# A change to a kernel

A Trainium2 kernel in Tile. Each change is traced through the code before it is run; then its result is given, and at the end why.

## The inputs

From the reference program:

~~~python
kernel_name = 'mk_conv_preact_d4_conv_nhwc192_a2f46e'
~~~

The reference program's inputs, by name, type and shape:

~~~text
x: float32 [8, 56, 56, 192]
L0_conv_p_w: float32 [576, 192]
L0_conv_p_b: float32 [576]
L0_conv_q_w: float32 [576, 192]
L0_conv_q_b: float32 [576]
L0_conv_v_w: float32 [576, 192]
L0_conv_v_b: float32 [576]
L0_conv_o_w: float32 [192, 576]
L0_conv_o_b: float32 [192]
L0_conv_slope: float32 [1, 576]
L0_conv_t1_w0: float32 [32, 1]
L0_conv_t1_b0: float32 [32]
L0_conv_t1_ws: float32 [3, 32, 32]
L0_conv_t1_bs: float32 [3, 32]
L0_conv_t1_wo: float32 [576, 32]
L0_conv_t1_bo: float32 [576]
L0_conv_t2_w0: float32 [32, 1]
L0_conv_t2_b0: float32 [32]
L0_conv_t2_ws: float32 [3, 32, 32]
L0_conv_t2_bs: float32 [3, 32]
L0_conv_t2_wo: float32 [576, 32]
L0_conv_t2_bo: float32 [576]
L1_conv_Wv: float32 [192, 192]
L1_conv_Wa: float32 [192, 486]
L1_conv_ba: float32 [486]
L1_conv_Wp: float32 [192, 192]
L1_conv_bp: float32 [192]
L2_conv_W_uv: float32 [192, 896]
L2_conv_b_uv: float32 [896]
L2_conv_gq_g: float32 [128]
L2_conv_gq_b: float32 [128]
L2_conv_gk_g: float32 [128]
L2_conv_gk_b: float32 [128]
L2_conv_lq_g: float32 [128]
L2_conv_lq_b: float32 [128]
L2_conv_lk_g: float32 [128]
L2_conv_lk_b: float32 [128]
L2_conv_rel_bias: float32 [225]
L2_conv_W_proj: float32 [384, 192]
L2_conv_b_proj: float32 [192]
L3_conv_A: float32 [192, 192]
L3_conv_Bv: float32 [192]
L3_conv_Cv: float32 [192]
L3_conv_Dv: float32 [192]
L3_conv_res_scale: float32 [1]
~~~

## The kernel

This version passes the check below. Parts that the changes do not touch are left out, as marked.

~~~python
from contextlib import ExitStack
import numpy as np
import concourse.bass as bass
import concourse.tile as tile
from concourse import mybir
F32 = mybir.dt.float32
AF = mybir.ActivationFunctionType
ALU = mybir.AluOpType
AX = mybir.AxisListType
PSUM = bass.MemoryType.PSUM
DRAM = bass.MemoryType.DRAM
C = 192
CP = 96
H = 56
HW = H * H
EPS = 1e-5
class Ctx:
    def __init__(self, tc):
        self.tc, self.nc, self.n = tc, tc.nc, 0
    def tile(self, pool, shape, tag, bufs=None):
        self.n += 1
        kw = {} if bufs is None else {"bufs": bufs}
        return pool.tile(list(shape), F32, tag=tag, name=f"{tag}_{self.n}", **kw)
def dma_queue(nc, i):
    return (nc.sync, nc.scalar)[i % 2]
class GroupNorm:
    def __init__(self, cx, es, gmat):
        self.cx = cx
        nc = cx.nc
        pool = es.enter_context(cx.tc.tile_pool(name="gn_c", bufs=1))
        self.g = cx.tile(pool, [CP, CP], "gmat")
        nc.sync.dma_start(self.g, gmat)
        self.eps = cx.tile(pool, [CP, 1], "eps")
        nc.vector.memset(self.eps, EPS)
        self.small = es.enter_context(cx.tc.tile_pool(name="gn_s", bufs=2))
    def __call__(self, xt, psum, tag="gn"):
        cx, nc = self.cx, self.cx.nc
        rstd = cx.tile(self.small, [CP, 2], "rstd")
        nbias = cx.tile(self.small, [CP, 2], "nbias")
        st = cx.tile(self.small, [CP, 2, 7, 6], "st")
        mv = cx.tile(self.small, [CP, 2, 2], "mv")
        for k in range(2):
            for j in range(7):
                nc.vector.bn_stats(st[:, k, j, :], xt[:, k, j * 448 : (j + 1) * 448])
            nc.vector.bn_aggr(mv[:, k, :], st[:, k, :, :].rearrange("p a b -> p (a b)"))
        mean = cx.tile(self.small, [CP, 2], "mean")
        nc.vector.tensor_copy(mean, mv[:, :, 0])
        gm = cx.tile(psum, [CP, 2], tag)
        nc.tensor.matmul(gm, self.g, mean, start=True, stop=True)
        gms = cx.tile(self.small, [CP, 2], "gms")
        nc.vector.tensor_copy(gms, gm)
        dev = cx.tile(self.small, [CP, 2], "dev")
        nc.vector.tensor_tensor(dev, mean, gms, ALU.subtract)
        nc.vector.tensor_tensor(dev, dev, dev, ALU.mult)
        nc.vector.tensor_tensor(dev, dev, mv[:, :, 1], ALU.add)
        gv = cx.tile(psum, [CP, 2], tag)
        nc.tensor.matmul(gv, self.g, dev, start=True, stop=True)
        sd = cx.tile(self.small, [CP, 2], "sd")
        nc.scalar.activation(sd, gv, AF.Sqrt, bias=self.eps)
        nc.vector.reciprocal(rstd, sd)
        nc.vector.scalar_tensor_tensor(nbias, gms, -1.0, rstd, ALU.mult, ALU.mult)
# ... lines 62 to 261 stand in the diff
    v[111] = 0.0
# ... lines 263 to 280 stand in the diff
            f"{t}_w0": i[f"{p}{t}_w0"].reshape(32, 1),
            f"{t}_b0": i[f"{p}{t}_b0"].reshape(32, 1),
# ... lines 283 to 289 stand in the diff
    return bass.AP(ap.tensor, ap.offset, [list(ap.ap[0]), *(list(d) for d in dims)])
def layer1(cx, xin, xout, w, consts):
    tc, nc = cx.tc, cx.nc
    B = len(xin)
    HD, KK, HEADS = 32, 9, 6
    N = 28
    NX = 14
    NG = 8
    NT, NR = 7, 4
    TW = NR * N
    NP = NX * KK
    W1 = H + 1
    HK = HEADS * KK
    scale = 0.25 * HD ** (-0.5)
    with ExitStack() as es:
        gn = GroupNorm(cx, es, consts["gmat"])
        cp = es.enter_context(tc.tile_pool(name="l1c", bufs=1))
        dp = es.enter_context(tc.tile_pool(name="l1d", bufs=3, space=DRAM))
        wv = cx.tile(cp, [CP, 2, C], "wv")
        nc.sync.dma_start(wv, w["Wv"].rearrange("(k p) c -> p k c", p=CP))
        wa = cx.tile(cp, [CP + 1, 2, KK * HK], "wa")
        nc.scalar.dma_start(wa[0:CP], w["Wa"].rearrange("(k p) c -> p k c", p=CP))
        nc.scalar.dma_start(wa[CP : CP + 1, 0], w["ba"])
        wp = cx.tile(cp, [CP, 2, C], "wp")
        nc.sync.dma_start(wp, w["Wp"].rearrange("(k p) c -> p k c", p=CP))
        bp = cx.tile(cp, [CP, 2], "bp")
        nc.scalar.dma_start(bp, w["bp"])
        xcs = [cx.tile(cp, [CP, 2, 2 * NR, N, KK], f"xc{i}") for i in range(2)]
        for xc in xcs:
            nc.vector.memset(xc[:, :, :, 0, :], 0.0)
        pools = [cx.tile(cp, [CP + 1, 2, 2 * NR, N], f"pool{i}") for i in range(2)]
        for pool4 in pools:
            nc.vector.memset(pool4[CP : CP + 1, 0], 4.0)
        bds = [cx.tile(cp, [NP, NG, NX, HK], f"bd{i}") for i in range(2)]
        for bd in bds:
            nc.gpsimd.memset(bd, 0.0)
        xp = es.enter_context(tc.tile_pool(name="l1x", bufs=2))
        wk = es.enter_context(tc.tile_pool(name="l1w", bufs=2))
        ps = es.enter_context(tc.tile_pool(name="l1p", bufs=2, space=PSUM))
        def load(b):
            xt = cx.tile(xp, [CP, 2, HW], "xt")
            for k in range(2):
                nc.sync.dma_start(xt[:, k], xin[b][:, k])
            return xt
        def patches(c):
            b, t0, nt, _ = chunks[c]
            xc, pool4 = xcs[c % 2], pools[c % 2]
            xt, (rstd, nbias) = xts[b], norms[b]
            y0, ny = NR * t0, NR * nt
            if t0 == 0:
                nc.gpsimd.memset(xc[:, :, 0, :, 0:3], 0.0)
            for k in range(2):
                s, o = rstd[:, k : k + 1], nbias[:, k : k + 1]
                v = xt[:, k].rearrange("p (y x) -> p y x", x=H)
                for q in range(KK):
                    i, j = divmod(q, 3)
# ... lines 346 to 348 left out
                    src = v[:, row : row + 2 * (ny - ry) - 1 : 2, x0 : x0 + 2 * (N - rx) - 1 : 2]
                    dst = xc[:, k, ry:ny, rx:, q]
                    if k == 0:
                        nc.scalar.activation(dst, src, AF.Identity, bias=o, scale=s)
                    else:
                        affine(nc.vector, dst, src, s, o)
                acc = pool4[0:CP, k, 0:ny]
                p = [xc[:, k, 0:ny, :, q] for q in (4, 5, 7, 8)]
                nc.gpsimd.tensor_tensor(acc, p[0], p[1], ALU.add)
                nc.gpsimd.tensor_tensor(acc, acc, p[2], ALU.add)
                nc.gpsimd.tensor_tensor(acc, acc, p[3], ALU.add)
        def attention(n):
            c, r0 = place[n]
            pool4 = pools[c % 2]
            pa = cx.tile(ps, [TW, HK, KK], "b")
            for k in range(2):
                nk = CP + 1 - k
                nc.tensor.matmul(
                    pa,
                    pool4[0:nk, k, r0 : r0 + NR, :],
                    wa[0:nk, k, :],
# ... lines 370 to 372 left out
            shape = [TW, HK, KK]
            top = cx.tile(wk, [TW, HK], "top")
            nc.vector.tensor_reduce(top, pa, AX.X, ALU.max)
            at = cx.tile(wk, shape, "at")
            nc.vector.tensor_tensor(at, pa, top.unsqueeze(2).to_broadcast(shape), ALU.subtract)
            nc.scalar.activation(at, at, AF.Exp, scale=scale)
            den = cx.tile(wk, [TW, HK], "den")
            nc.vector.tensor_reduce(den, at, AX.X, ALU.add)
            nc.vector.reciprocal(den, den)
            aq = cx.tile(wk, [TW, KK, HK], "aq")
            nc.vector.tensor_tensor(
                aq.rearrange("n q f -> n f q"), at, den.unsqueeze(2).to_broadcast(shape), ALU.mult
            )
            ad = cx.tile(dp, [TW, KK, HK], "ad")
            nc.sync.dma_start(ad, aq)
            return ad
        def spread(n, ad):
            bd = bds[n % 2]
            av = ad.rearrange("(g x) q f -> x q g f", x=NX)
            for x in range(NX):
                nc.sync.dma_start(bd[x * KK : (x + 1) * KK, :, x, :], av[x])
        def values(n):
            c, r0 = place[n]
            xc = xcs[c % 2]
            v = cx.tile(wk, [NP, NG, C], "v")
            for r in range(NR):
                pv = cx.tile(ps, [NP, 2, C], "v")
                for u in range(2):
                    for k in range(2):
                        nc.tensor.matmul(
                            pv[:, u, :],
                            xc[:, k, r0 + r, u * NX : (u + 1) * NX, :],
# ... lines 405 to 408 left out
                nc.scalar.copy(v[:, 2 * r : 2 * r + 2, :], pv)
            return v
        def attend(n, v, before):
            bd = bds[n % 2]
            now = [cx.tile(ps, [CP, 8, W1], f"y{c}") for c in range(2)]
            for g in range(NG):
                r, half = divmod(g, 2)
                x0 = N * half
                parts = []
                if r:
                    parts.append((now, 2 * r - 1, 0, 3))
                else:
                    parts.append((now, 0, 1, 2))
                    if before is not None:
                        parts.append((before, 7, 0, 1))
                for banks, row, i0, ni in parts:
                    for c in range(2):
                        for j0, nj in ((0, 2), (2, 1)):
                            for u in range(3):
                                h = 3 * c + u
                                rows = slice(u * HD, (u + 1) * HD)
                                nc.tensor.matmul(
                                    sub(banks[c][rows, row, x0 + j0 :], (2, NX), (W1, ni), (1, nj)),
                                    v[:, g, h * HD : (h + 1) * HD],
                                    sub(bd[:, g, 0, h * KK + 3 * i0 + j0 :], (HK, NX), (3, ni), (1, nj)),
                                    start=(g == 0 and banks is now and j0 == 0),
                                    stop=True,
                                    skip_group_check=True,
                                )
            return now
        def fold(xt, t, banks):
            ys = cx.tile(wk, [CP, 2, 8, H], "ys")
            for c in range(2):
                nc.scalar.copy(ys[:, c], banks[c][:, :, 1:])
            for m in range(2):
                pf = cx.tile(ps, [CP, 8 * H], "b")
                for k in range(2):
                    nc.tensor.matmul(
                        pf, wp[:, k, m * CP : (m + 1) * CP], ys[:, k], start=(k == 0), stop=(k == 1)
                    )
                xv = xt[:, m, t * 8 * H : (t + 1) * 8 * H]
                nc.vector.scalar_tensor_tensor(xv, pf, bp[:, m : m + 1], xv, ALU.add, ALU.add)
        def store(b, xt):
# ... lines 452 to 467 left out
        banks = None
        for n, (b, t) in enumerate(strips):
# ... lines 470 to 483 left out
            banks = now
# ... lines 485 to 497 left out
def layer2(cx, xin, xout, w, consts):
    tc, nc = cx.tc, cx.nc
    B = len(xin)
    E, S, WT = 384, 128, 64
    NCH = (HW + 127) // 128
    UNITS = [(4 * u, min(4, NCH - 4 * u)) for u in range((NCH + 3) // 4)]
    with ExitStack() as es:
        gn = GroupNorm(cx, es, consts["gmat"])
        cp = es.enter_context(tc.tile_pool(name="l2c", bufs=1))
        dp = es.enter_context(tc.tile_pool(name="l2d", bufs=1, space=DRAM))
# ... lines 508 to 510 left out
        def load(pool, b):
            xt = cx.tile(pool, [CP, 2, HW], "xt")
            for k in range(2):
                nc.sync.dma_start(xt[:, k], xin[b][:, k])
            return xt
        def normalize(b, xt, xw):
            for k in range(2):
                s, o = norms[:, b, 0, k : k + 1], norms[:, b, 1, k : k + 1]
                for r in range(7):
                    src = xt[:, k, r * 448 : (r + 1) * 448].rearrange("p (i v j) -> p v i j", i=8, j=8)
                    dst = xw[0:CP, k, r * 448 : (r + 1) * 448].rearrange("p (v i j) -> p v i j", i=8, j=8)
                    if r % 2:
                        nc.scalar.activation(dst, src, AF.Identity, bias=o, scale=s)
                    else:
                        affine(nc.vector, dst, src, s, o)
        with ExitStack() as ps1:
            c1 = ps1.enter_context(tc.tile_pool(name="l2c1", bufs=1))
            xp = ps1.enter_context(tc.tile_pool(name="l2x1", bufs=2))
            wk = ps1.enter_context(tc.tile_pool(name="l2w1", bufs=3))
            psa = ps1.enter_context(tc.tile_pool(name="l2a1", bufs=3, space=PSUM))
            psk = ps1.enter_context(tc.tile_pool(name="l2k1", bufs=1, space=PSUM))
# ... lines 532 to 602 left out
        c2 = es.enter_context(tc.tile_pool(name="l2c2", bufs=1))
        psb = es.enter_context(tc.tile_pool(name="l2b", bufs=8, space=PSUM))
# ... lines 605 to 614 left out
        bias = cx.tile(c2, [128, WT], "bias")
# ... lines 616 to 624 left out
        tables = []
        with tc.tile_pool(name="l2t", bufs=1) as tp:
# ... lines 627 to 643 left out
        xp = es.enter_context(tc.tile_pool(name="l2x", bufs=2))
        wp = es.enter_context(tc.tile_pool(name="l2xw", bufs=1))
        wk = es.enter_context(tc.tile_pool(name="l2w", bufs=2))
        n_unit = 0
        xt = load(xp, 0)
# ... lines 649 to 777 left out
def layer3(cx, xin, xout, w, consts):
    tc, nc = cx.tc, cx.nc
    B = len(xin)
    G = 2 if B % 2 == 0 else 1
    NS = G * H + G
    with ExitStack() as es:
        gn = GroupNorm(cx, es, consts["gmat"])
        cp = es.enter_context(tc.tile_pool(name="l3c", bufs=1))
# ... lines 786 to 793 left out
        bv, cv = vec[:, 0, :], vec[:, 1, :]
        xp = es.enter_context(tc.tile_pool(name="l3x", bufs=2))
        hp = es.enter_context(tc.tile_pool(name="l3h", bufs=1))
        wk = es.enter_context(tc.tile_pool(name="l3w", bufs=2))
        psc = es.enter_context(tc.tile_pool(name="l3p", bufs=3, space=PSUM))
        psg = es.enter_context(tc.tile_pool(name="l3g", bufs=2, space=PSUM))
        def load(g):
            xt = cx.tile(xp, [CP, 2, G, HW], "xt")
            for i in range(G):
                for k in range(2):
                    nc.sync.dma_start(xt[:, k, i], xin[g * G + i][:, k])
            return xt
# ... lines 806 to 829 left out
        def step(h, t):
            ps = cx.tile(psc, [CP, 2, NS], "h")
            for m in range(2):
                for k in range(2):
                    nc.tensor.matmul(
                        ps[:, m, :],
                        am[:, k, m * CP : (m + 1) * CP],
                        h[:, k, t - 1, :],
                        start=(k == 0),
                        stop=(k == 1),
                    )
            nc.vector.tensor_tensor(h[:, :, t, :], ps, h[:, :, t, :], ALU.add)
# ... lines 842 to 857 left out
        xt = load(0)
        for g in range(B // G):
            nxt = load(g + 1) if g + 1 < B // G else None
            hh = cx.tile(hp, [CP, 2, H, NS], "hh")
# ... lines 862 to 877 left out
    cx = Ctx(tc)
    B = d["x"].shape[0]
    with ExitStack() as es:
        dp = es.enter_context(tc.tile_pool(name="mid", bufs=1, space=DRAM))
# ... lines 882 to 884 left out
        ims.append([out[b] for b in range(B)])
# ... lines 886 to 892 left out
    B = x.shape[0]
# ... lines 894 to 915 left out
~~~

## The check

Each version is built for the chip and then run in the instruction-level simulator with its race detector on. The run must end, and the outputs must be finite and agree with the reference within bounds. A version can fail by a data race, a semaphore race, a deadlock, NaN or inf, wrong values, a read of memory that it has not written, or a refusal by the build. The simulator fills memory that was never written with NaN and refuses most reads of bytes that still belong to an earlier tile. Tile gives a tile its slot at its first write; tiles of one tag take their slots in the order in which the code first writes them, while other ready work may be reordered; a deadlock over slots is found when the kernel is built. The race detector takes semaphore waits and drains, with what follows from them, as order. Queue order serves between TensorE's matmuls and transposes, except in the row-tile case below; on another engine it does not order a compute instruction's write after an earlier compute instruction's read, whatever the distance. It also counts as data races, when nothing orders them, two engines on one PSUM bank and 32-partition quadrant, reads included; two matmuls from different row tiles of one tiling mode into one bank and quadrant; and two Pool instructions in which different Q7 cores both read or both write the same 16 partitions, the cores being counted from each operand's start partition. A wait on an engine's compute instruction covers its earlier compute instructions. Most reads of SBUF or PSUM bytes last written under another tensor's name are refused, padding included.

## Change 1, to the kernel above

~~~diff
--- before.py
+++ after.py
@@ -62,200 +62,485 @@
         return rstd, nbias
 def affine(eng, out, in_, scale, bias):
     eng.tensor_scalar(out, in_, scale, bias, ALU.mult, ALU.add)
+CA, CB = 128, 64
+HH, HQ = H // 2, HW // 2
+def image_dma(queue, dram, xa, xb, store=False):
+    parts = [(xa[0:CP], dram[:, 0]), (xa[CP:CA], dram[0 : CA - CP, 1])]
+    for h in range(2):
+        parts.append((xb[h * CB : (h + 1) * CB], dram[CA - CP :, 1, h * HQ : (h + 1) * HQ]))
+    for s, d in parts:
+        if store:
+            queue.dma_start(d, s)
+        else:
+            queue.dma_start(s, d)
+def sub(ap, *dims):
+    return bass.AP(ap.tensor, ap.offset, [list(ap.ap[0]), *(list(d) for d in dims)])
+class GroupNormSplit:
+    def __init__(self, cx, es, gmat):
+        self.cx = cx
+        nc = cx.nc
+        pool = es.enter_context(cx.tc.tile_pool(name="gs_c", bufs=1))
+        self.g = cx.tile(pool, [128, 2, 2, 128], "gmat")
+        nc.sync.dma_start(self.g, gmat)
+        self.eps = cx.tile(pool, [128, 1], "eps")
+        nc.vector.memset(self.eps, EPS)
+        self.small = es.enter_context(cx.tc.tile_pool(name="gs_s", bufs=2))
+    def spread(self, psum, tag, v):
+        nc = self.cx.nc
+        ps = self.cx.tile(psum, [128, 2], tag)
+        for m in range(2):
+            for k in range(2):
+                nc.tensor.matmul(
+                    ps[:, m : m + 1], self.g[:, k, m, :], v[:, k : k + 1], start=(k == 0), stop=(k == 1)
+                )
+        return ps
+    def __call__(self, xa, xb, psum, tag):
+        cx, nc = self.cx, self.cx.nc
+        mv = cx.tile(self.small, [128, 2, 2], "mv")
+        for k, (x, n) in enumerate(((xa, 7), (xb, 4))):
+            st = cx.tile(self.small, [128, n, 6], f"st{k}")
+            w = x.shape[-1] // n
+            for j in range(n):
+                nc.vector.bn_stats(st[:, j, :], x[:, j * w : (j + 1) * w])
+            nc.vector.bn_aggr(mv[:, k, :], st.rearrange("p a b -> p (a b)"))
+        mean = cx.tile(self.small, [128, 2], "mean")
+        nc.vector.tensor_copy(mean, mv[:, :, 0])
+        gms = cx.tile(self.small, [128, 2], "gms")
+        nc.vector.tensor_copy(gms, self.spread(psum, tag, mean))
+        dev = cx.tile(self.small, [128, 2], "dev")
+        nc.vector.tensor_tensor(dev, mean, gms, ALU.subtract)
+        nc.vector.tensor_tensor(dev, dev, dev, ALU.mult)
+        nc.vector.tensor_tensor(dev, dev, mv[:, :, 1], ALU.add)
+        sd = cx.tile(self.small, [128, 2], "sd")
+        nc.scalar.activation(sd, self.spread(psum, tag, dev), AF.Sqrt, bias=self.eps)
+        rstd = cx.tile(self.small, [128, 2], "rstd")
+        nc.vector.reciprocal(rstd, sd)
+        nbias = cx.tile(self.small, [128, 2], "nbias")
+        nc.vector.scalar_tensor_tensor(nbias, gms, -1.0, rstd, ALU.mult, ALU.mult)
+        return rstd, nbias
 def layer0(cx, xin, xout, w, consts):
     tc, nc = cx.tc, cx.nc
     B = len(xin)
-    D1, NDC = 576, 6
+    NS, DS = 9, 64
+    NC = 5
     NP = 112
+    T2, T1 = slice(0, H), slice(64, 64 + H)
     with ExitStack() as es:
-        gn = GroupNorm(cx, es, consts["gmat"])
+        gn = GroupNormSplit(cx, es, w["gmat"])
         cp = es.enter_context(tc.tile_pool(name="l0c", bufs=1))
         dp = es.enter_context(tc.tile_pool(name="l0d", bufs=1, space=DRAM))
-        ident = cx.tile(cp, [H, H], "ident")
-        nc.sync.dma_start(ident, consts["ident"][0:H, 0:H])
-        toep = []
+        np_ = es.enter_context(tc.tile_pool(name="l0n", bufs=2))
+        wk = es.enter_context(tc.tile_pool(name="l0w", bufs=2))
+        ps1 = es.enter_context(tc.tile_pool(name="l0a", bufs=4, space=PSUM))
+        ps2 = es.enter_context(tc.tile_pool(name="l0b", bufs=2, space=PSUM))
+        def load_raw(b):
+            xa, xb = cx.tile(np_, [CA, HW], "xa"), cx.tile(np_, [128, HQ], "xb")
+            image_dma(nc.sync, xin[b], xa, xb)
+            return xa, xb
+        first = load_raw(0)
+        ident = cx.tile(cp, [128, 128], "ident")
+        nc.sync.dma_start(ident, consts["ident"])
+        wqv = [cx.tile(cp, [128, 9, 128], f"wqv{k}") for k in range(2)]
+        wp = [cx.tile(cp, [128, NC, 128], f"wp{k}") for k in range(2)]
+        for k in range(2):
+            nc.scalar.dma_start(wqv[k], w[f"w_qv{k}"])
+        bqv = cx.tile(cp, [128, 9], "bqv")
+        nc.scalar.dma_start(bqv, w["b_qv"])
+        eds = []
         with ExitStack() as pes:
             pp = pes.enter_context(tc.tile_pool(name="l0p", bufs=1))
-            pps = pes.enter_context(tc.tile_pool(name="l0pp", bufs=2, space=PSUM))
             rpe = cx.tile(pp, [32, NP], "rpe")
             nc.sync.dma_start(rpe, consts["rpe"])
-            sl = cx.tile(pp, [CP, NDC], "sl")
+            sl = cx.tile(pp, [DS, NS], "sl")
             nc.sync.dma_start(sl, w["slope"])
             nc.vector.tensor_scalar(sl, sl, 0.0, 1.0, ALU.max, ALU.min)
             nc.vector.tensor_scalar(sl, sl, 1.0 - 0.95, 0.95, ALU.mult, ALU.add)
-            decay = cx.tile(pp, [CP, NDC, NP], "decay")
+            decay = cx.tile(pp, [DS, NP, NS], "decay")
             nc.vector.memset(decay, 1.0)
-            nc.vector.tensor_copy(decay[:, :, 56], sl)
-            nc.vector.tensor_copy(decay[:, :, 54], sl)
+            nc.vector.tensor_copy(decay[:, 56, :], sl)
+            nc.vector.tensor_copy(decay[:, 54, :], sl)
             n = 1
             while n < 55:
                 m = min(n, 55 - n)
-                for dc in range(NDC):
-                    by = decay[:, dc, 55 + n : 56 + n]
-                    nc.vector.tensor_scalar(
-                        decay[:, dc, 56 + n : 56 + n + m], decay[:, dc, 56 : 56 + m], by, None, ALU.mult
-                    )
-                    nc.vector.tensor_scalar(
-                        decay[:, dc, 55 - n - m : 55 - n], decay[:, dc, 55 - m : 55], by, None, ALU.mult
-                    )
+                by = decay[:, 55 + n : 56 + n, :].to_broadcast([DS, m, NS])
+                nc.vector.tensor_tensor(
+                    decay[:, 56 + n : 56 + n + m, :], decay[:, 56 : 56 + m, :], by, ALU.mult
+                )
+                nc.vector.tensor_tensor(
+                    decay[:, 55 - n - m : 55 - n, :], decay[:, 55 - m : 55, :], by, ALU.mult
+                )
                 n += m
             for t in (1, 2):
-                w0 = cx.tile(pp, [32, 1], f"w0{t}")
-                b0 = cx.tile(pp, [32, 1], f"b0{t}")
-                ws = cx.tile(pp, [32, 3, 32], f"ws{t}")
-                bs = cx.tile(pp, [32, 3], f"bs{t}")
-                wo = cx.tile(pp, [32, D1], f"wo{t}")
-                bo = cx.tile(pp, [CP, NDC], f"bo{t}")
+                w0 = cx.tile(pp, [32, 1], "mw0")
+                b0 = cx.tile(pp, [32, 1], "mb0")
+                ws = cx.tile(pp, [32, 3, 32], "mws")
+                bs = cx.tile(pp, [32, 3], "mbs")
+                wo = cx.tile(pp, [32, NS * DS], "mwo")
+                bo = cx.tile(pp, [DS, NS], "mbo")
                 for i, (dst, name) in enumerate(
                     ((w0, "w0"), (b0, "b0"), (ws, "ws"), (bs, "bs"), (wo, "wo"), (bo, "bo"))
                 ):
                     dma_queue(nc, i).dma_start(dst, w[f"t{t}_{name}"])
-                hh = cx.tile(pp, [32, NP], f"h{t}", bufs=2)
+                hh = cx.tile(pp, [32, NP], "mh", bufs=2)
                 affine(nc.vector, hh, rpe, w0, b0)
                 nc.vector.tensor_scalar(hh, hh, 0.0, None, ALU.max)
                 for i in range(3):
-                    ps = cx.tile(pps, [32, NP], "mlp")
+                    ps = cx.tile(ps1, [32, NP], "b")
                     nc.tensor.matmul(ps, ws[:, i, :], hh, start=True, stop=True)
-                    hh = cx.tile(pp, [32, NP], f"h{t}", bufs=2)
+                    hh = cx.tile(pp, [32, NP], "mh", bufs=2)
                     nc.vector.tensor_scalar(hh, ps, bs[:, i : i + 1], 0.0, ALU.add, ALU.max)
-                e = cx.tile(pp, [CP, NDC, NP], f"e{t}")
-                for dc in range(NDC):
-                    ps = cx.tile(pps, [CP, NP], "mlpo")
-                    nc.tensor.matmul(ps, wo[:, dc * CP : (dc + 1) * CP], hh, start=True, stop=True)
+                e = cx.tile(pp, [DS, NS, NP], f"e{t}")
+                for s in range(NS):
+                    ps = cx.tile(ps1, [DS, NP], "b")
+                    nc.tensor.matmul(ps, wo[:, s * DS : (s + 1) * DS], hh, start=True, stop=True)
                     nc.vector.scalar_tensor_tensor(
-                        e[:, dc, :], ps, bo[:, dc : dc + 1], decay[:, dc, :], ALU.add, ALU.mult
+                        e[:, s, :], ps, bo[:, s : s + 1], decay[:, :, s], ALU.add, ALU.mult
                     )
-                ed = cx.tile(dp, [CP, NDC, NP], f"ed{t}")
-                nc.sync.dma_start(ed, e)
-                tx = cx.tile(dp, [H, NDC, CP, H], f"tx{t}")
-                for j in range(H):
-                    dma_queue(nc, j).dma_start(
-                        tx[j], ed[:, :, 55 - j : 111 - j].rearrange("p k i -> k p i")
+                ed = cx.tile(dp, [NS * DS + 1, NP], f"ed{t}")
+                nc.sync.dma_start(ed[0 : NS * DS].rearrange("(s d) o -> d s o", d=DS), e)
+                nc.sync.dma_start(ed[NS * DS :], e[0:1, 0, :])
+                eds.append(ed)
+        xp = es.enter_context(tc.tile_pool(name="l0x", bufs=1))
+        tables = [cx.tile(dp, [2, H, DS, H], f"tt{s}") for s in range(NS)]
+        for k in range(2):
+            nc.scalar.dma_start(wp[k], w[f"w_p{k}"])
+        bp = cx.tile(cp, [128, NC], "bp")
+        nc.scalar.dma_start(bp, w["b_p"])
+        wo = cx.tile(cp, [128, NC, C], "wo")
+        nc.scalar.dma_start(wo, w["w_o"])
+        bo = cx.tile(cp, [128, 2], "bo")
+        nc.scalar.dma_start(bo, w["b_o"])
+        qv = cx.tile(cp, [128, H, 120], "qv")
+        nc.vector.memset(qv[:, :, H:64], 0.0)
+        ND = DS * H
+        qq = cx.tile(cp, [120, ND + 8], "qq")
+        tts = [cx.tile(cp, [120, ND + 8], f"tt{i}") for i in range(2)]
+        for t in (qq, *tts):
+            nc.vector.memset(t[:, ND:], 0.0)
+        seen = cx.tile(cp, [120, 4], "seen")
+        def normalize(xa, xb):
+            rstd, nbias = gn(xa, xb, ps1, "b")
+            for k, x in enumerate((xa, xb)):
+                affine(nc.vector, x, x, rstd[:, k : k + 1], nbias[:, k : k + 1])
+        def toeplitz(b, s):
+            full = tts[(b * NS + s) % 2]
+            tt = full[:, 0:ND].rearrange("p (d i) -> p d i", i=H)
+            if b:
+                for r, rows in enumerate((T2, T1)):
+                    nc.sync.dma_start(tt[rows], tables[s][r])
+                return full
+            n = DS // 4
+            for u in range(4):
+                st = cx.tile(wk, [120, n, NP], "st", bufs=1)
+                for r, rows in enumerate((T2, T1)):
+                    ed = eds[1 - r]
+                    at = ed.offset + (s * DS + u * n) * NP
+                    src = bass.AP(ed.tensor, at, [[1, H], [1, n * NP]])
+                    nc.sync.dma_start(st[rows].rearrange("p d o -> p (d o)"), src)
+                    nc.gpsimd.tensor_copy(tt[rows, u * n : (u + 1) * n, :], st[rows, :, 0:H])
+            for r, rows in enumerate((T2, T1)):
+                nc.sync.dma_start(tables[s][r], tt[rows])
+            return full
+        def project(xn, c, g):
+            n = 7 * H
+            sqv = []
+            tail = c == NC - 1
+            def gates(m):
+                j = 2 * c + m
+                ps = cx.tile(ps2, [128, 2, 512], "c")
+                for h in range(2):
+                    at = h * HQ + g * n
+                    nc.tensor.matmul(
+                        ps[:, h, 0:n], wqv[0][:, j, :], xn[0][:, at : at + n], start=True, stop=False
                     )
-                toep.append(tx)
-        wqv = cx.tile(cp, [CP + 1, 2, NDC, C], "wqv")
-        nc.sync.dma_start(wqv[0:CP], w["w_qv"].rearrange("(k p) c d -> p k c d", p=CP))
-        nc.scalar.dma_start(wqv[CP : CP + 1, 0], w["b_qv"])
-        wp = cx.tile(cp, [CP, 2, D1], "wp")
-        nc.sync.dma_start(wp, w["w_p"].rearrange("(k p) d -> p k d", p=CP))
-        bp = cx.tile(cp, [CP, NDC], "bp")
-        nc.scalar.dma_start(bp, w["b_p"])
-        wo = cx.tile(cp, [CP, NDC, C], "wo")
-        nc.scalar.dma_start(wo, w["w_o"].rearrange("(k p) c -> p k c", p=CP))
-        bo = cx.tile(cp, [CP, 2], "bo")
-        nc.scalar.dma_start(bo, w["b_o"])
-        xs = cx.tile(cp, [CP + 1, 2, H, 120], "xs")
-        nc.vector.memset(xs[:, :, :, H:64], 0.0)
-        nc.vector.memset(xs[CP : CP + 1, 0, :, 0:H], 1.0)
-        nc.vector.memset(xs[CP : CP + 1, 0, :, 64:120], 1.0)
-        lt = cx.tile(cp, [120, CP, H], "lt")
-        rt = cx.tile(cp, [120, CP, H], "rt")
-        nc.gpsimd.memset(lt[32:64], 0.0)
-        nc.gpsimd.memset(rt[32:64], 0.0)
-        ot = cx.tile(cp, [H, H, CP], "ot")
-        xp = es.enter_context(tc.tile_pool(name="l0x", bufs=2))
-        wk = es.enter_context(tc.tile_pool(name="l0w", bufs=2))
-        psa = es.enter_context(tc.tile_pool(name="l0a", bufs=2, space=PSUM))
-        psb = es.enter_context(tc.tile_pool(name="l0b", bufs=4, space=PSUM))
-        def load(b):
-            xt = cx.tile(xp, [CP, 2, HW], "xt")
+                for h in range(2):
+                    rows = slice(h * CB, (h + 1) * CB)
+                    nc.tensor.matmul(
+                        ps[:, h, 0:n], wqv[1][rows, j, :], xn[1][rows, g * n : (g + 1) * n],
+                        start=False, stop=True,
+                    )
+                if tail:
+                    for i, name in enumerate("qv"):
+                        t = cx.tile(wk, [128, 2, n], f"s{name}")
+                        rows = slice(i * DS, (i + 1) * DS)
+                        nc.scalar.activation(
+                            t[0:DS], ps[rows, :, 0:n], AF.Silu, bias=bqv[rows, j : j + 1]
+                        )
+                        sqv.append(t[0:DS])
+                else:
+                    t = cx.tile(wk, [128, 2, n], "sq" if m == 0 else "sv")
+                    nc.scalar.activation(t, ps[:, :, 0:n], AF.Silu, bias=bqv[:, j : j + 1])
+                    sqv.append(t)
+                if len(sqv) == 2:
+                    multiply()
+            def multiply():
+                rows = slice(0, DS if tail else 128)
+                nc.vector.tensor_tensor(
+                    sub(qv[rows, 7 * g :, 64 + H - 1 :], (HH * 120, 2), (120, 7), (-1, H)),
+                    *(t.rearrange("p u (h w) -> p u h w", w=H) for t in sqv), ALU.mult,
+                )
+                for u in range(2):
+                    eng = nc.vector if g == 3 and u else nc.gpsimd
+                    eng.tensor_tensor(
+                        sub(qv[rows, :, H - 1 - 7 * g - HH * u :], (120, H), (-1, 7)),
+                        *(t[:, u].rearrange("p (h w) -> p w h", w=H) for t in sqv), ALU.mult,
+                    )
+            return [lambda m=m: gates(m) for m in range(1 if tail else 2)]
+        def turn(s, k, ps=None):
+            e = s % 2 * DS
+            ps = cx.tile(ps1, [120, DS, 8], "b") if ps is None else ps
+            for i in range(8):
+                nc.tensor.transpose(
+                    ps[:, :, i], qv[e : e + DS, 8 * k + i, :], ident[e : e + DS, e : e + DS]
+                )
+            return lambda: keep(k, ps)
+        def keep(k, ps):
+            dst = qq[:, 0:ND].rearrange("p (d i) -> p d i", i=H)[:, :, 8 * k : 8 * k + 8]
+            if k % 2:
+                nc.scalar.copy(dst, ps)
+            else:
+                nc.vector.tensor_copy(dst, ps)
+        def ahead(s):
+            ps = cx.tile(ps2, [128, 2, 512], "c")
             for k in range(2):
-                nc.sync.dma_start(xt[:, k], xin[b][:, k])
-            return xt
-        def normalize(xt):
-            rstd, nbias = gn(xt, psb, "b")
-            for k in range(2):
-                v = xt[:, k].rearrange("p (h w) -> p h w", w=H)
-                s, o = rstd[:, k : k + 1], nbias[:, k : k + 1]
-                affine(nc.vector, xs[0:CP, k, :, 64:120], v, s, o)
-                nc.scalar.activation(
-                    xs[0:CP, k, :, 0:H].rearrange("p w h -> p h w"), v, AF.Identity, bias=o, scale=s
+                kept.append(turn(s, k, ps[0:120, k].rearrange("p (d i) -> p d i", i=8)))
+        def convolve(s, tt, ot, between):
+            tail = s == NS - 1
+            for r in range(2 if tail else 1):
+                banks = [cx.tile(ps1, [128, 8, H], "b") for _ in range(4)]
+                def product(rows, k, v, u, first):
+                    d = (r * 32 if tail else u * 32) + 8 * k + v
+                    a, b = (qq, tt) if rows is T2 else (tt, qq)
+                    nc.tensor.matmul(
+                        banks[k][u * 64 : (u + 1) * 64, v, :],
+                        a[rows, d * H : d * H + 64],
+                        b[rows, d * H : (d + 1) * H],
+                        start=(first and v == 0), stop=True, skip_group_check=True,
+                    )
+                for i, (k2, k1) in enumerate(((0, 2), (1, 3), (2, 0), (3, 1))):
+                    if i == 2:
+                        for k in range(4):
+                            src = banks[k][0 : H if tail else 120, 7, H - 1 :]
+                            dst = seen[0 : H if tail else 120, k : k + 1]
+                            if k % 2:
+                                nc.scalar.copy(dst, src)
+                            else:
+                                nc.vector.tensor_copy(dst, src)
+                        for f in between[r]:
+                            f()
+                    for v in range(8):
+                        for u in range(1 if tail else 2):
+                            product(T2, k2, v, u, i < 2)
+                            product(T1, k1, v, u, i < 2)
+                for k in (2, 0, 3, 1):
+                    if tail:
+                        dst = ot[0:H, :, r * 32 + 8 * k : r * 32 + 8 * k + 8]
+                        src = banks[k][0:H].rearrange("p d h -> p h d")
+                    else:
+                        d0 = s % 4 * 32 + 8 * k
+                        dst, src = ot[:, d0 : d0 + 8, :], banks[k][0:120]
+                    if k % 2:
+                        nc.scalar.copy(dst, src)
+                    else:
+                        nc.vector.tensor_copy(dst, src)
+        def add(m, j, x, ps):
+            if j == 0:
+                nc.vector.scalar_tensor_tensor(x, ps, bo[:, m : m + 1], x, ALU.add, ALU.add)
+            else:
+                nc.vector.tensor_tensor(x, ps, x, ALU.add)
+        def post(j, xn, ot, acc):
+            n = 4 * H
+            def gate(g):
+                pss = [cx.tile(ps2, [128, 2, 512], "c") for _ in range(2)]
+                for u in range(2):
+                    for h in range(2):
+                        at = h * HQ + g * n
+                        nc.tensor.matmul(
+                            pss[u][:, h, 0:n], wp[0][:, 2 * j + u, :], xn[0][:, at : at + n],
+                            start=True, stop=False,
+                        )
+                for u in range(2):
+                    for h in range(2):
+                        rows = slice(h * CB, (h + 1) * CB)
+                        nc.tensor.matmul(
+                            pss[u][:, h, 0:n], wp[1][rows, 2 * j + u, :],
+                            xn[1][rows, g * n : (g + 1) * n], start=False, stop=True,
+                        )
+                sps = []
+                for u in range(2):
+                    sp = cx.tile(wk, [128, 2, n], f"sp{u}")
+                    nc.scalar.activation(
+                        sp, pss[u][:, :, 0:n], AF.Silu, bias=bp[:, 2 * j + u : 2 * j + u + 1]
+                    )
+                    sps.append(sp)
+                pt = cx.tile(ps2, [128, 2, 512], "c")
+                for h in range(2):
+                    for i in range(4):
+                        nc.tensor.transpose(
+                            pt[:, h, i * 120 : (i + 1) * 120],
+                            ot[:, :, h * HH + 4 * g + i],
+                            ident[0:120, 0:120],
+                        )
+                pos = []
+                for u in range(2):
+                    po = cx.tile(wk, [128, 2, 4, H], f"po{u}")
+                    src = pt[:, :, 0:480].rearrange("p h (i c) -> p h i c", c=120)
+                    nc.vector.tensor_tensor(
+                        po, sps[u].rearrange("p h (i c) -> p h i c", c=H),
+                        src[:, :, :, u * 64 : u * 64 + H], ALU.mult,
+                    )
+                    pos.append(po.rearrange("p h i c -> p h (i c)"))
+                return pos
+            def out(g, pos):
+                if g == 6:
+                    both = cx.tile(ps2, [128, 2, 512], "c")
+                    pa, pb = both[:, 0, 0 : 2 * n].rearrange("p (h i) -> p h i", h=2), both[:, 1, 0:n]
+                else:
+                    pa, pb = cx.tile(ps1, [128, 2, n], "b"), cx.tile(ps1, [128, n], "b")
+                for u in range(2):
+                    nc.tensor.matmul(
+                        pa, wo[:, 2 * j + u, 0:CA], pos[u], start=(u == 0), stop=(u == 1)
+                    )
+                for u in range(2):
+                    for h in range(2):
+                        nc.tensor.matmul(
+                            pb[h * CB : (h + 1) * CB], wo[:, 2 * j + u, CA:], pos[u][:, h, :],
+                            start=(u == 0), stop=(u == 1), skip_group_check=True,
+                        )
+                xv = acc[0].rearrange("p (h c) -> p h c", h=2)[:, :, g * n : (g + 1) * n]
+                add(0, j, xv, pa)
+                add(1, j, acc[1][:, g * n : (g + 1) * n], pb)
+            state = {}
+            def step(g):
+                if g < 7:
+                    state[g] = gate(g)
+                if g and g != 6:
+                    out(g - 1, state.pop(g - 1))
+            steps = [lambda g=g: step(g) for g in range(8)]
+            steps.insert(6, lambda: out(5, state.pop(5)))
+            return steps
+        def post_tail(xn, ot, acc):
+            n = 7 * H
+            sides = [slice(p * DS, (p + 1) * DS) for p in range(2)]
+            def rows(x, r0, p):
+                return x.rearrange("p (i two w) -> p i two w", two=2, w=H)[:, r0 : r0 + 7, p, :]
+            def step(g):
+                ps = cx.tile(ps2, [128, 2, 512], "c")
+                for h in range(2):
+                    for p in range(2):
+                        nc.tensor.matmul(
+                            ps[sides[p], h, 0:n], wp[0][:, NC - 1, 0:DS],
+                            rows(xn[0], h * 14 + g * 7, p),
+                            start=True, stop=False, skip_group_check=True,
+                        )
+                for p in range(2):
+                    for h in range(2):
+                        nc.tensor.matmul(
+                            ps[sides[p], h, 0:n], wp[1][sides[h], NC - 1, 0:DS],
+                            rows(xn[1][sides[h]], g * 7, p),
+                            start=False, stop=True, skip_group_check=True,
+                        )
+                sp = cx.tile(wk, [128, 2, n], "sq")
+                nc.scalar.activation(sp, ps[:, :, 0:n], AF.Silu, bias=bp[:, NC - 1 : NC])
+                pt = cx.tile(ps2, [128, 2, 512], "c")
+                for h in range(2):
+                    for i in range(7):
+                        r = h * HH + g * 14 + 2 * i
+                        nc.tensor.transpose(
+                            pt[:, h, i * H : (i + 1) * H],
+                            ot[0:H, r : r + 2, :].rearrange("p i d -> p (i d)"),
+                            ident[0:H, 0:H],
+                        )
+                po = cx.tile(wk, [128, 2, n], "sv")
+                nc.vector.tensor_tensor(po, sp, pt[:, :, 0:n], ALU.mult)
+                for h in range(2):
+                    pas = [cx.tile(ps1, [128, n], "b") for _ in range(2)]
+                    for p in range(2):
+                        nc.tensor.matmul(
+                            pas[p], wo[sides[p], NC - 1, 0:CA], po[sides[p], h, :], start=True, stop=True
+                        )
+                    for p in range(2):
+                        add(0, NC - 1, rows(acc[0], h * 14 + g * 7, p), pas[p].rearrange("p (i w) -> p i w", w=H))
+                pbs = [cx.tile(ps1, [128, n], "b") for _ in range(2)]
+                for h in range(2):
+                    for p in range(2):
+                        nc.tensor.matmul(
+                            pbs[p][sides[h]], wo[sides[p], NC - 1, CA:], po[sides[p], h, :],
+                            start=True, stop=True, skip_group_check=True,
+                        )
+                for p in range(2):
+                    add(1, NC - 1, rows(acc[1], g * 7, p), pbs[p].rearrange("p (i w) -> p i w", w=H))
+            return [lambda g=g: step(g) for g in range(2)]
+        def merge(a, b):
+            n = max(len(a), len(b))
+            for i in range(n):
+                for x in (a, b):
+                    for f in x[i * len(x) // n : (i + 1) * len(x) // n]:
+                        f()
+        def new_acc(b):
+            acc = cx.tile(xp, [CA, HW], "acca"), cx.tile(xp, [128, HQ], "accb")
+            image_dma(nc.sync, xin[b], *acc)
+            return acc
+        es.enter_context(tc.manual_schedule(engines={mybir.EngineType.PE}))
+        xn = first
+        normalize(*xn)
+        tt = toeplitz(0, 0)
+        for g in range(4):
+            merge(project(xn, 0, g), [])
+        fill, after, nxt, kept = [], None, None, []
+        for b in range(B):
+            acc = None
+            for s in range(NS):
+                even, end = s % 2 == 0, s == NS - 1
+                last = b == B - 1
+                for f in kept:
+                    f()
+                hold = 2 if end and last else 0
+                merge(
+                    [lambda k=k: turn(s, k)() for k in range(len(kept), 7)], fill[: len(fill) - hold]
                 )
-        def load_toeplitz(dc):
-            nc.sync.dma_start(lt[0:H], toep[1][:, dc])
-            nc.sync.dma_start(rt[64:120], toep[0][:, dc])
-        def qv(dc, g):
-            ps = cx.tile(psa, [120, 2, 512], "qv")
-            for u in range(4):
-                i = 4 * g + u
-                for k in range(2):
-                    nk = CP + 1 - k
-                    nc.tensor.matmul(
-                        ps[:, u // 2, (u % 2) * C : (u % 2 + 1) * C],
-                        xs[0:nk, k, i, :],
-                        wqv[0:nk, k, dc, :],
-                        start=(k == 0),
-                        stop=(k == 1),
-                    )
-            sq = cx.tile(wk, [120, 2, 2, 2, CP], "sq")
-            nc.scalar.activation(
-                sq.rearrange("p a b c d -> p a (b c d)"), ps[:, :, 0 : 2 * C], AF.Silu
-            )
-            sv = sq.rearrange("p a b c d -> p (a b) c d")
-            for eng, dst, r in ((nc.vector, rt, 0), (nc.gpsimd, lt, 64)):
-                eng.tensor_tensor(
-                    dst[r : r + H, :, 4 * g : 4 * g + 4].rearrange("p d i -> p i d"),
-                    sv[r : r + H, :, 0, :],
-                    sv[r : r + H, :, 1, :],
-                    ALU.mult,
-                )
-        def convolve():
-            for g in range(12):
-                ps = cx.tile(psb, [H, 8, H], "b")
-                for u in range(8):
-                    d = 8 * g + u
-                    nc.tensor.matmul(ps[:, u, :], lt[:, d, :], rt[:, d, :], start=True, stop=True)
-                dst = ot[:, :, 8 * g : 8 * g + 8].rearrange("p w d -> p d w")
-                if g % 3 == 2:
-                    nc.scalar.copy(dst, ps)
+                fill, kept = fill[len(fill) - hold :], []
+                if after is not None:
+                    image_dma(nc.sync, xout[b - 1], *after, store=True)
+                    after = None
+                if s == 0:
+                    acc = new_acc(b)
+                    if not last:
+                        nxt = load_raw(b + 1)
+                if s == 5 and not last:
+                    normalize(*nxt)
+                if not (end and last):
+                    t_next = toeplitz(b + end, (s + 1) % NS)
+                if s % 4 == 0:
+                    ot = cx.tile(cp, [H, H, DS] if end else [120, 128, H], "ot")
+                if end and last:
+                    between = [fill[0:1], fill[1:2]]
+                elif even and not end:
+                    between = [[lambda: ahead(s + 1)]]
                 else:
-                    nc.vector.tensor_copy(dst, ps)
-        def post(xt, dc, g):
-            pt = cx.tile(psb, [CP, 8, H], "b")
-            for u in range(8):
-                nc.tensor.transpose(pt[:, u, :], ot[:, 8 * g + u, :], ident)
-            pp = cx.tile(psb, [CP, 8, H], "b")
-            for k in range(2):
-                nc.tensor.matmul(
-                    pp,
-                    wp[:, k, dc * CP : (dc + 1) * CP],
-                    xs[0:CP, k, 8 * g : 8 * g + 8, 0:H],
-                    start=(k == 0),
-                    stop=(k == 1),
-                )
-            sp = cx.tile(wk, [CP, 8, H], "sp")
-            nc.scalar.activation(sp, pp, AF.Silu, bias=bp[:, dc : dc + 1])
-            po = cx.tile(wk, [CP, 8, H], "po")
-            nc.vector.tensor_tensor(po, sp, pt, ALU.mult)
-            for m in range(2):
-                py = cx.tile(psb, [CP, 8, H], "b")
-                nc.tensor.matmul(py, wo[:, dc, m * CP : (m + 1) * CP], po, start=True, stop=True)
-                xv = xt[:, m].rearrange("p (h w) -> p w h", w=H)[:, 8 * g : 8 * g + 8, :]
-                if dc == 0:
-                    nc.vector.scalar_tensor_tensor(xv, py, bo[:, m : m + 1], xv, ALU.add, ALU.add)
-                else:
-                    nc.vector.tensor_tensor(xv, py, xv, ALU.add)
-        xt = load(0)
-        for b in range(B):
-            normalize(xt)
-            nxt = load(b + 1) if b + 1 < B else None
-            for dc in range(NDC):
-                load_toeplitz(dc)
-                for g in range(14):
-                    qv(dc, g)
-                    if dc and g % 2:
-                        post(xt, dc - 1, g // 2)
-                convolve()
-            for g in range(7):
-                post(xt, NDC - 1, g)
-            for k in range(2):
-                nc.scalar.dma_start(xout[b][:, k], xt[:, k])
-            xt = nxt
+                    c = 0 if end else s // 2 + 1
+                    steps = [f for g in range(4) for f in project(nxt if end else xn, c, g)]
+                    n = 2 if end else 1
+                    merge(steps[:-n], [])
+                    between = [[f] for f in steps[-n:]]
+                convolve(s, tt, ot, between)
+                fill = post(s // 4, xn, ot, acc) if s in (3, 7) else []
+                tt = t_next
+            fill, after = post_tail(xn, ot, acc), acc
+            xn = nxt
+        merge(fill, [])
+        image_dma(nc.sync, xout[B - 1], *after, store=True)
 def gn_matrix():
     g = np.zeros((CP, CP), np.float32)
     for i in range(0, CP, 6):
         g[i : i + 6, i : i + 6] = 1.0 / 6.0
     return g
+def gn_matrix_split():
+    group = np.arange(C) // 6
+    of = np.stack([group[:CA], np.tile(group[CA:], 2)])
+    g = (of[:, :, None, None] == of[None, None]).astype(np.float32)
+    g *= np.array([1 / 6, 1 / 12], np.float32)[:, None, None, None]
+    return g.transpose(1, 0, 2, 3)
 def rpe_row():
     k = np.arange(112)
     v = np.where(k < 55, -(k + 1.0), k - 55.0)
@@ -263,18 +548,37 @@
     return np.broadcast_to(v.astype(np.float32), (32, 112)).copy()
 def lay_l0(i):
     p = "L0_conv_"
+    q, v = i[p + "q_w"].T, i[p + "v_w"].T
+    cols = []
+    for c in range(4):
+        cols += [(q, range(128 * c, 128 * c + 128)), (v, range(128 * c, 128 * c + 128))]
+    qv = np.stack(
+        [a[:, list(r)] for a, r in cols] + [np.concatenate([q[:, 512:], v[:, 512:]], axis=1)], axis=1
+    )
+    bq, bv = i[p + "q_b"], i[p + "v_b"]
+    bqv = np.stack(
+        [(bq if n % 2 == 0 else bv)[list(r)] for n, (_, r) in enumerate(cols)]
+        + [np.concatenate([bq[512:], bv[512:]])],
+        axis=1,
+    )
+    sub, d = np.divmod(np.arange(128), 32)
+    order = [256 * j + 64 * sub + 32 * u + d for j in range(2) for u in range(2)]
+    order.append(512 + np.arange(128) % 64)
+    pw, ow = i[p + "p_w"].T, i[p + "o_w"].T
+    wp = np.stack([pw[:, o] for o in order], axis=1)
+    twice = lambda a: np.concatenate([a[CA:], a[CA:]])
+    bo = i[p + "o_b"]
     out = {
-        "w_qv": np.concatenate(
-            [i[p + "q_w"].T.reshape(C, 6, CP), i[p + "v_w"].T.reshape(C, 6, CP)], axis=2
-        ),
-        "b_qv": np.concatenate(
-            [i[p + "q_b"].reshape(1, 6, CP), i[p + "v_b"].reshape(1, 6, CP)], axis=2
-        ),
-        "w_p": i[p + "p_w"].T,
-        "b_p": i[p + "p_b"].reshape(6, CP).T,
-        "w_o": i[p + "o_w"].T,
-        "b_o": i[p + "o_b"].reshape(2, CP).T,
-        "slope": i[p + "slope"].reshape(6, CP).T,
+        "w_qv0": qv[:CA],
+        "w_qv1": twice(qv),
+        "b_qv": bqv,
+        "w_p0": wp[:CA],
+        "w_p1": twice(wp),
+        "b_p": np.stack([i[p + "p_b"][o] for o in order], axis=1),
+        "w_o": np.stack([ow[o] for o in order], axis=1),
+        "b_o": np.stack([bo[:CA], np.tile(bo[CA:], 2)], axis=1),
+        "slope": i[p + "slope"].reshape(9, 64).T,
+        "gmat": gn_matrix_split(),
     }
     for t in ("t1", "t2"):
         out |= {
@@ -283,7 +587,7 @@
             f"{t}_ws": i[f"{p}{t}_ws"].transpose(2, 0, 1),
             f"{t}_bs": i[f"{p}{t}_bs"].T,
             f"{t}_wo": i[f"{p}{t}_wo"].T,
-            f"{t}_bo": i[f"{p}{t}_bo"].reshape(6, CP).T,
+            f"{t}_bo": i[f"{p}{t}_bo"].reshape(9, 64).T,
         }
     return {n: np.ascontiguousarray(a) for n, a in out.items()}
 def sub(ap, *dims):
~~~

### Trace

1. Hunks in order.
- Helpers: `image_dma`, an early `sub`, and `GroupNormSplit` (pools `gs_c`, `gs_s`; one PSUM tile `[128, 2]` per `spread`).
- `layer0` is rewritten. PSUM pools are `ps1` (4 bufs, tag "b") and `ps2` (2 bufs of `[128, 2, 512]`, tag "c"). SBUF tiles are `qv`, `qq`, two `tts`, `ot`, `seen`, plus DRAM `ed` and `tables`. PE is put under `manual_schedule`.
- `gn_matrix_split` and `lay_l0` give the new weight layouts.
- The last hunk reshapes `bo` to (9, 64).

2. PSUM: "b" takes 4 banks, and "c" is 2 x 512 x 4 = 4096 bytes, two banks, times 2. The total is 8 of 8.

3. SBUF in bytes per partition.
- `gmat` 2048, `eps` 32, norm smalls 512 x 2 = 1024, `ident` 512, `wqv` 9216, `bqv` 64, `wp` 5120, `bp`, `bo` and `seen` 96, `wo` 3840.
- `qv` 26880, `qq` 14368, `tts` 28736, `ot` 28672 (the larger shape).
- `np_` is (12544 + 6272) x 2 = 37632, and `xp` is 18816.
- `wk`: `st` 7168, sq and sv 12544, sp and po 14336, together 34048.
- The sum is 211104. The skill gives 224 - 16 = about 208 KiB, so about 1,700 remain. The `pp` pool (about 16352) closes before `xp` (18816) opens, so it adds nothing. The sum fits, narrowly.

4. Do row tiles clash in `convolve`? T2 is rows 0:56 (row tile 0) and T1 is rows 64:120 (row tile 64). The pairs (0,2), (1,3), (2,0), (3,1) never share a bank inside one pass. Passes 2 and 3 put the other row tile into each bank. Before them, at `if i == 2`, each bank's element (7, 55) is copied to `seen` over partitions 0:120, or 0:56 in the tail. That read waits for PE's last write of the bank, and the next PE write of the bank waits for the read, because same-bank pairs of two engines are serialized. PE to DVE or ACT to PE is a semaphore chain, so the two row tiles are ordered.

5. Accumulation there: `start=(first and v == 0)`. At v=0 the u=0 matmul clears quadrants 0-1 and u=1 clears 2-3. Later v values find clear bits and overwrite, and passes 2 and 3 add. This is the Trainium skill's idiom of one `first_mm` per bank and quadrant.

6. Other row tiles.
- `gates`: a K=128 matmul goes into bank h, then row tile h goes into bank h only. The pair in `gate` is the same.
- `post_tail`: `wp[1][sides[h]]` goes to bank h, `pas[p]` and `pbs[p]` take only row tile p.
- `turn`: one e per bank.
No bank receives two row tiles of one mode without a reader between.

7. M=64 columns: `a[rows, d * H : d * H + 64]`. At d=63 it ends at 3528 + 64 = 3592 = ND + 8, the tile's end, and `memset(t[:, ND:], 0.0)` wrote the last eight. For smaller d the extra eight columns are the next d's data, which is finite. They land in the last eight of the 64 output partitions and are dropped: for u=0 by `src[:, :, :, u * 64 : u * 64 + H]`, for u=1 by `banks[k][0:120]`, and in the tail by `banks[k][0:H]`.

8. `qv` indices. T1 writes row 7g + 28u + h, column 119 - w; g=3, u=1, h=6 gives row 55. T2 writes column 55 - 7g - 28u - h, whose minimum is 55 - 21 - 28 - 6 = 0. Columns 56:64 are memset. All 120 columns are written before `turn`. For c=4 only partitions 0:64 are written, and s=8 has e=0.

9. Toeplitz source: `[[1, H], [1, n * NP]]` from (s*64 + 16u)*112. The largest end is 576*112 + 54, inside the extra row filled by `ed[NS * DS :]`. tt[p, d, i] is ed[d][i + p], with p the reversed position, and `qv` is reversed too, so ed[55 - j + i] of the old code returns. T2 uses `eds[1]` along h and T1 uses `eds[0]` along w, as before. For b>0 `tables[s]` was written at b=0.

10. Are Pool operands core-aligned? The `tt`/`st` copies start both operands at 0 or both at 64, and the same bytes always have the same start. The `qv` products start every operand at 0, the tail included through `t[0:DS]`. The copies agree with each other and so do the products; a T1 copy from 64 and a product from 0 do not, and need an order between them.

11. PE-order deadlock over slots.
- In `convolve` all four "b" banks are held, and `between` holds project steps, `ahead`, or the last two post steps. Project and `ahead` take only "c". Step 6 runs `gate(6)` alone, on "c". Step 7 runs `out(6)`, whose `g == 6` branch also takes "c". None needs "b".
- The `ahead` tile is drained by `for f in kept: f()` at the head of the next s, before any other "c" use.
- In `gate`, two `pss` fill "c" and `pt` waits for a Silu of earlier matmuls. There is no cycle.

12. Is `ot` (one slot) rewritten before its last reader? At s=4 and s=0 the fill runs in the merge before the new tile. In the last image at s=8, steps 6 and 7 are held. `gate(6)` transposes the old `ot` in `between[0]`, and the new `ot` is first written after the passes of r=0. The slot is taken at the first write, so the order in the code is feasible. `acc` (one slot): the tail merge and the store precede `new_acc`. `np_` (two slots): image b-1's last reader, `post_tail`, precedes `load_raw(b + 1)`.

13. Closures: `lambda: ahead(s + 1)` is called within the same s. `kept` is rebound before `ahead` appends to it. `steps.insert(6, ...)` gives step 5, out 5, step 6, step 7; every state is popped once. `po` has two live tiles in two slots.

14. Layout maths: the order 256j + 64 sub + 32u + d matches `d0 = s % 4 * 32 + 8 * k` with d = 32u + 8k + v. The tail has `ot[0:H, r : r + 2, :]`, so partition p*64 + d matches `sides[p]`, with weights duplicated by `512 + np.arange(128) % 64`. The norm matrix weights 1/6 for full rows and 1/12 for each half are right for equal halves. bn_stats widths are 448 and 392. The residual `acc` reloads raw x and gets `bo` once, at j=0.

15. Operand rules: the po product reads one PSUM tensor; patterns keep three free dims; no Pool operand is in PSUM. The size of `consts["ident"]`, now taken whole as 128 x 128, and the way `w` is built are in left-out lines.

16. Weighing: no fault was found. The riskiest access is the second row tile's accumulation into each bank, closed by the copies into `seen`; second is the narrow space margin. The forecast is a pass.

Verdict before the run: it passes the check (chance of passing: 77 in 100).

### Result

The version passed the check. It also gave the right result on a Trainium2 chip.

## Why change 1 passed

A near version failed with a data race:

~~~text
PsumBankConflict: PSUM bank conflict (core 0): PE WRITE(b_153_535) and the earlier PE WRITE(b_153_535) both use PSUM bank 3, partitions 0-31, and nothing orders them: the earlier instruction is PE instruction #141 and engine PE is only synchronized with PE instructions through #123. PSUM collision: two Tensor Engine matmuls from different row tiles (stationary operands at SBUF partitions 0 and 64, tiling mode 64x64) write the same PSUM bank quadrant (partitions 0-55 and 0-55) without ordering. The PE array runs different row tiles of one tiling mode concurrently; on trn2 this is NRT error 1004 (PSUM_COLLISION) at 4 or more fp32 columns per matmul and silently wrong sums at 1-2 columns.
[cut]
~~~

From that version to this one (the hunks that bear on the fault; 9 others are left out):

~~~diff
--- before.py
+++ after.py
@@ -214,8 +213,10 @@
         qv = cx.tile(cp, [128, H, 120], "qv")
         nc.vector.memset(qv[:, :, H:64], 0.0)
-        qq = cx.tile(cp, [120, DS, H], "qq")
-        for _ in range(4):
-            z = cx.tile(ps1, [128, 512], "b")
-            nc.vector.memset(z, 0.0)
+        ND = DS * H
+        qq = cx.tile(cp, [120, ND + 8], "qq")
+        tts = [cx.tile(cp, [120, ND + 8], f"tt{i}") for i in range(2)]
+        for t in (qq, *tts):
+            nc.vector.memset(t[:, ND:], 0.0)
+        seen = cx.tile(cp, [120, 4], "seen")
         def normalize(xa, xb):
             rstd, nbias = gn(xa, xb, ps1, "b")
@@ -301,12 +313,24 @@
                     a, b = (qq, tt) if rows is T2 else (tt, qq)
                     nc.tensor.matmul(
-                        banks[k][u * 64 : u * 64 + H, v, :], a[rows, d, :], b[rows, d, :],
+                        banks[k][u * 64 : (u + 1) * 64, v, :],
+                        a[rows, d * H : d * H + 64],
+                        b[rows, d * H : (d + 1) * H],
                         start=(first and v == 0), stop=True, skip_group_check=True,
                     )
-                for k2, k1 in ((0, 2), (1, 3), (2, 0), (3, 1)):
+                for i, (k2, k1) in enumerate(((0, 2), (1, 3), (2, 0), (3, 1))):
+                    if i == 2:
+                        for k in range(4):
+                            src = banks[k][0 : H if tail else 120, 7, H - 1 :]
+                            dst = seen[0 : H if tail else 120, k : k + 1]
+                            if k % 2:
+                                nc.scalar.copy(dst, src)
+                            else:
+                                nc.vector.tensor_copy(dst, src)
+                        for f in between[r]:
+                            f()
                     for v in range(8):
                         for u in range(1 if tail else 2):
-                            product(T2, k2, v, u, k2 < 2)
-                            product(T1, k1, v, u, k1 > 1)
+                            product(T2, k2, v, u, i < 2)
+                            product(T1, k1, v, u, i < 2)
                 for k in (2, 0, 3, 1):
                     if tail:
~~~

The weakest place is `convolve`: each PSUM bank takes matmuls whose stationary operands start at partition 0 (`T2`) and at partition 64 (`T1`). Inside one pass the pairs ((0, 2), (1, 3), (2, 0), (3, 1)) keep them in different banks, but passes 2 and 3 put the other row tile into a bank that PE wrote earlier.

The rule is the PSUM page's and the message's: different row tiles of one tiling mode may not write one bank and quadrant unordered, and PE queue order does not serve there.

What orders them is the block under `if i == 2:`. It reads element `[..., 7, H - 1 :]` of every bank into `seen`. Tile makes each read wait for PE's earlier writes of that bank, and the next PE write wait for the read.

The near version ran `for k2, k1 in (...)` with nothing between passes. Its message names two PE writes of one tile, row tiles at 0 and 64, mode 64x64, with PE synchronized only through #123 when the earlier write was #141. The message prints no line, but its "partitions 0-55 and 0-55" of a "b" tile fit the near version's `product`, which wrote `banks[k][u * 64 : u * 64 + H, v, :]` from `T2` and `T1`. The outputs also grew from 56 to 64 partitions, with padding columns zeroed in `qq` and `tts`.

The trace in hindsight. Step 4 decided it: it named the row-tile hazard and closed it with the `seen` copies.

Step 11 holds. `ahead` runs only at s = 0, 2, 4 and 6, and its tile is drained at the head of the next s, as the step says. Its "Step 6" and "Step 7" are `step(6)` and `step(7)`, the last two entries of `steps` after the insert.



Step 15 rested on left-out lines for `consts["ident"]` and `w`; the run settles both. It also settles step 3's narrow margin as enough and step 11's slot order as free of deadlock.

To carry over. When matmuls from two row tiles of one tiling mode accumulate into one PSUM bank and quadrant, look for something that orders them, such as, in Tile, another engine's read of that bank between them, since PE queue order does not order such row tiles.
